# A change to a kernel

A Trainium2 kernel in Tile for eight cores. Each change is traced through the code before it is run; then its result is given, and at the end why.

## The inputs

From the reference program:

~~~python
kernel_name = 'mk_cond_resid_d4_seqx_r2_d6897f'
~~~

The reference program's inputs, by name, type and shape, before any split over the cores:

~~~text
x: bfloat16 [32, 128, 2048]
cond_128: bfloat16 [32, 128]
fside_S_0: bfloat16 [128]
L0_cond_weight: bfloat16 [128, 32, 9]
L0_cond_c_weight: bfloat16 [128, 128]
L1_cond_W0: bfloat16 [128, 128]
L1_cond_b0: bfloat16 [128]
L1_cond_W1: bfloat16 [128, 128]
L1_cond_b1: bfloat16 [128]
L1_cond_W2: bfloat16 [128, 8]
L1_cond_b2: bfloat16 [8]
L1_cond_weight: bfloat16 [8, 128, 128, 1]
L1_cond_bias_k: bfloat16 [8, 128]
L2_cond_weight: bfloat16 [128, 32, 9]
L2_cond_c_weight: bfloat16 [128, 128]
L3_cond_W0: bfloat16 [128, 128]
L3_cond_b0: bfloat16 [128]
L3_cond_W1: bfloat16 [128, 128]
L3_cond_b1: bfloat16 [128]
L3_cond_W2: bfloat16 [128, 8]
L3_cond_b2: bfloat16 [8]
L3_cond_weight: bfloat16 [8, 128, 128, 1]
L3_cond_bias_k: bfloat16 [8, 128]
~~~

## The kernel

This version passes the check below.

~~~python
import math
from concourse import mybir
from concourse.libnrt import PhysicalAddress, logical_to_physical_core_id
from concourse.masks import make_identity
from concourse.replica_groups import get_dma_mask_from_physical
ALL = ("core_a", "core_b", "hbm")
ET = mybir.EngineType
ACT = mybir.ActivationFunctionType
OP = mybir.AluOpType
BF = mybir.dt.bfloat16
F32 = mybir.dt.float32
P, L, K, NS, NE = 128, 2048, 9, 4, 8
PAD = 4
def input_shard_spec():
    return {"x": (ALL, None, None), "cond_128": (ALL, None)}
def rep(ap, n):
    return ap.unsqueeze(1).broadcast_to([ap.shape[0], n, ap.shape[1]])
def kernel(tc, ins, outs):
    nc = tc.nc
    out = outs[0]
    H = 64
    N = 256
    U = 2 * N
    NU = L // U
    with (
        tc.sbuf_pool(name="const", bufs=1) as cp,
        tc.sbuf_pool(name="work", bufs=2) as wp,
        tc.psum_pool(name="psum", bufs=6) as pp,
    ):
        def ps():
            return pp.tile([P, 512], F32, name="ps", tag="ps")
        def tiny(n):
            return pp.tile([P, 512], F32, name="small", tag="small", bufs=2)[:, 0:n]
        def sb(shape, dt, name):
            return cp.tile(shape, dt, name=name)
        condT = sb([P, NS], BF, "condT")
        W0, W1, W2, b0, b1, b2, Wn, bkz, wn, cw = ({} for _ in range(10))
        for l in (1, 3):
            W0[l] = sb([P, P], BF, f"W0_{l}")
            W1[l] = sb([P, P], BF, f"W1_{l}")
            W2[l] = sb([P, NE], BF, f"W2_{l}")
            b0[l] = sb([P, 1], BF, f"b0_{l}")
            b1[l] = sb([P, 1], BF, f"b1_{l}")
            b2[l] = sb([P, NE], BF, f"b2_{l}")
            Wn[l] = sb([P, 8, P], BF, f"Wn_{l}")
            bkz[l] = sb([P, P], BF, f"bkz_{l}")
        for l in (0, 2):
            wn[l] = sb([P, 32 * K], BF, f"wn_{l}")
            cw[l] = sb([P, P], BF, f"cw_{l}")
        fs = sb([P, 1], BF, "fs")
        xs = [sb([P, L + 2 * PAD], BF, f"x{s}") for s in range(NS)]
        x2 = [sb([P, L + 2 * PAD], BF, f"x2_{s}") for s in range(2)]
        mine = [t[:, PAD : PAD + L] for t in xs]
        xin = ins["x"]
        def col(ap):
            return ap.unsqueeze(1)
        def xload(q, s, a, b):
            q.dma_start(out=xs[s][:, PAD + a : PAD + b], in_=xin[s, :, a:b])
        def wl(q, l, name, t):
            src = ins[f"L{l}_cond_{name}"]
            if name in ("W0", "W1", "W2"):
                q.dma_start(out=t[l][:], in_=src[:, :])
            elif name in ("b0", "b1"):
                q.dma_start(out=t[l][:], in_=col(src[:]))
            elif name == "b2":
                q.dma_start(out=t[l][0:1, :], in_=src[:].unsqueeze(0))
            elif name == "weight":
                q.dma_start(out=t[l][:].rearrange("p a i -> p (a i)"), in_=src[:, :, :, :].rearrange("k (h a) i u -> (k h) (a i u)", a=8))
            else:
                q.dma_start(out=t[l][:].rearrange("(k r) o -> k r o", r=16)[:, 0, :], in_=src[:, :])
        def wnat(q, l):
            q.dma_start(out=wn[l][:], in_=ins[f"L{l}_cond_weight"][:, :, :].rearrange("o c k -> o (c k)"))
        with tc.manual_schedule(engines={ET.PE, ET.Activation, ET.DVE, ET.Pool, ET.SP}):
            sy, ac, po = nc.sync, nc.scalar, nc.gpsimd
            zero = sb([P, 512], BF, "zero")
            nc.vector.memset(zero[:], 0.0)
            for l in (1, 3):
                nc.vector.memset(b2[l][:], 0.0)
                nc.vector.memset(bkz[l][:], 0.0)
            warm = sb([P, 1], BF, "warm")
            ones = sb([P, P], BF, "ones")
            nc.vector.memset(ones[:], 1.0)
            ones16 = sb([P, P], BF, "ones16")
            nc.vector.memset(ones16[:], 1.0 / 16)
            sy.dma_start(out=condT[:], in_=ins["cond_128"][:, :].rearrange("b d -> d b"))
            wl(sy, 1, "W0", W0)
            wl(sy, 1, "b0", b0)
            wl(sy, 1, "W1", W1)
            wl(sy, 1, "W2", W2)
            wnat(sy, 0)
            xload(sy, 0, 0, 520)
            wl(sy, 1, "weight", Wn)
            wl(sy, 3, "W0", W0)
            wl(sy, 3, "b0", b0)
            wl(sy, 3, "W1", W1)
            wl(sy, 3, "W2", W2)
            wnat(sy, 2)
            sy.dma_start(out=fs[:], in_=col(ins["fside_S_0"][:]))
            xload(sy, 0, 520, 1032)
            wl(sy, 3, "weight", Wn)
            xload(sy, 0, 1032, L)
            xload(sy, 1, 0, 1032)
            xload(sy, 1, 1032, L)
            for s in (2, 3):
                xload(sy, s, 0, L)
            ac.activation(out=warm[:], in_=zero[:, 0:1], func=ACT.Gelu)
            wl(po, 1, "b1", b1)
            wl(po, 1, "b2", b2)
            ident = sb([P, P], BF, "ident")
            po.memset(ident[:], 0.0)
            po.affine_select(out=ident[:], in_=ident[:], compare_op=OP.not_equal, fill=1.0, base=0, pattern=[[-1, P]], channel_multiplier=1)
            wl(po, 3, "b1", b1)
            wl(po, 3, "b2", b2)
            for l in (0, 2):
                po.dma_start(out=cw[l][:], in_=ins[f"L{l}_cond_c_weight"][:, :])
            wl(po, 1, "bias_k", bkz)
            wl(po, 3, "bias_k", bkz)
            for t in xs + x2:
                nc.vector.memset(t[:, 0:PAD], 0.0)
                nc.vector.memset(t[:, L + PAD : L + 2 * PAD], 0.0)
            maskh = sb([P, 2], F32, "maskh")
            nc.vector.reduce_sum(out=maskh[:], in_=ident[:].rearrange("p (a h c) -> p h a c", h=2, c=32), axis=mybir.AxisListType.XY)
            identm = [sb([P, P], BF, f"identm{h}") for h in range(2)]
            for h in range(2):
                nc.vector.tensor_scalar(out=identm[h][:], in0=ident[:], scalar1=maskh[:, h : h + 1], scalar2=None, op0=OP.mult)
            pat16 = sb([P, 16], F32, "pat16")
            nc.vector.reduce_sum(out=pat16[:], in_=ident[:].rearrange("p (k r) -> p r k", r=16), axis=mybir.AxisListType.X)
            nc.vector.tensor_scalar(out=pat16[:], in0=pat16[:], scalar1=2.0, scalar2=None, op0=OP.mult)
            idents = (ident, sb([P, P], BF, "identS"))
            for h in range(2):
                nc.vector.tensor_copy(out=idents[1][:, H * h : H * h + H], in_=ident[:, H * (1 - h) : H * (1 - h) + H])
            D, pw = {}, {}
            def conv_weights(l, ts, eng):
                if l not in D:
                    D[l] = sb([P, K, H], BF, f"D{l}")
                p = ps()
                wv = wn[l][:].rearrange("o (c k) -> o k c", k=K)
                for i, t in enumerate(ts):
                    for g in range(4):
                        r = slice(32 * g, 32 * g + 32)
                        blk = identm[g % 2][:, H * (g // 2) : H * (g // 2) + H]
                        nc.tensor.matmul(p[r, H * i : H * i + H], lhsT=wv[:, t, :], rhs=blk, start=True, stop=t != PAD)
                    if t == PAD:
                        for g in range(4):
                            r = slice(32 * g, 32 * g + 32)
                            blk = identm[g % 2][:, H * (g // 2) : H * (g // 2) + H]
                            nc.tensor.matmul(p[r, H * i : H * i + H], lhsT=ident[:, r], rhs=blk, start=False, stop=True)
                o = D[l][:, ts[0] : ts[-1] + 1, :].rearrange("p t o -> p (t o)")
                (eng.copy if eng is ac else eng.tensor_copy)(out=o, in_=p[:, 0 : H * len(ts)])
            cb = {}
            def conv_bias_T():
                p = tiny(2 * P)
                t = sb([P, 2 * P], BF, "cwT")
                for i, l in enumerate((0, 2)):
                    nc.tensor.matmul(p[:, i * P : i * P + P], lhsT=cw[l][:], rhs=ident[:], start=True, stop=True)
                ac.copy(out=t[:], in_=p)
                return t
            def conv_bias(t):
                p = tiny(2 * NS)
                c = sb([P, 2 * NS], BF, "cb")
                for i in range(2):
                    nc.tensor.matmul(p[:, i * NS : i * NS + NS], lhsT=t[:, i * P : i * P + P], rhs=condT[:], start=True, stop=True)
                    cb[2 * i] = c[:, i * NS : i * NS + NS]
                ac.activation(out=c[:], in_=p, func=ACT.Identity, bias=fs[:])
            hid, attp, sel, epart = {}, {}, {}, {}
            rs, W2rep, b2rep, zz = {}, {}, {}, {}
            def mlp0(l):
                p = tiny(NS)
                nc.tensor.matmul(p[:, 0:NS], lhsT=W0[l][:], rhs=condT[:], start=True, stop=True)
                hid[l, 0] = sb([P, NS], BF, f"h0_{l}")
                ac.activation(out=hid[l, 0][:], in_=p[:, 0:NS], func=ACT.Gelu, bias=b0[l][:])
            def mlp1(l):
                p = tiny(NS)
                nc.tensor.matmul(p[:, 0:NS], lhsT=W1[l][:], rhs=hid[l, 0][:], start=True, stop=True)
                hid[l, 1] = sb([P, NS], BF, f"h1_{l}")
                ac.activation(out=hid[l, 1][:], in_=p[:, 0:NS], func=ACT.Gelu, bias=b1[l][:])
            def rep16(l):
                for d, t, nm in ((W2rep, W2, "W2rep"), (b2rep, b2, "b2rep")):
                    d[l] = sb([P, P], BF, f"{nm}{l}")
                    nc.vector.tensor_copy(out=d[l][:].rearrange("p (k h) -> p k h", h=16), in_=t[l][:].unsqueeze(2).broadcast_to([P, NE, 16]))
            def mlp2(l):
                p, pz = tiny(NS * NE), tiny(NS)
                for n in range(NS):
                    nc.tensor.matmul(p[:, n * NE : (n + 1) * NE], lhsT=hid[l, 1][:, n : n + 1].broadcast_to([P, P]), rhs=W2[l][:], start=n == 0, stop=False)
                nc.tensor.matmul(p[:, 0 : NS * NE], lhsT=ones[:], rhs=rep(b2[l][:], NS), start=False, stop=True)
                nc.tensor.matmul(pz[:, 0:NS], lhsT=W2rep[l][:], rhs=hid[l, 1][:], start=True, stop=False)
                nc.tensor.matmul(pz[:, 0:NS], lhsT=b2rep[l][:], rhs=ones[:, 0:NS], start=False, stop=True)
                mx = sb([P, NS], F32, f"mx_{l}")
                nc.vector.reduce_max(out=mx[:], in_=p[:, 0 : NS * NE].rearrange("p (n k) -> p n k", n=NS), axis=mybir.AxisListType.X)
                z = sb([P, NS], F32, f"z_{l}")
                nc.vector.tensor_sub(out=z[:], in0=pz[:, 0:NS], in1=mx[:])
                zz[l] = z
            def mlp3(l):
                z = zz[l]
                ac.activation(out=z[:], in_=z[:], func=ACT.Tanh, scale=-0.5)
                nc.vector.tensor_scalar(out=z[:], in0=z[:], scalar1=1.0, scalar2=None, op0=OP.add)
                nc.vector.reciprocal(out=z[:], in_=z[:])
                sel[l] = sb([P, NS, 16], BF, f"sel_{l}")
                nc.vector.scalar_tensor_tensor(out=sel[l][:], in0=z[:].unsqueeze(2).broadcast_to([P, NS, 16]), scalar=-0.5, in1=rep(pat16[:], NS), op0=OP.add, op1=OP.mult)
                epart[l] = sb([P, NS], BF, f"ep_{l}")
                nc.vector.tensor_scalar(out=epart[l][:], in0=z[:], scalar1=-0.5, scalar2=2.0, op0=OP.add, op1=OP.mult)
            pa, AT, aggb = {}, {}, {}
            def agg_mm(l):
                pa[l] = [ps(), ps()]
                pS = tiny(NS)
                AT[l] = [sb([P, NS, P], BF, f"AT{l}_{v}") for v in range(2)]
                for a in range(8):
                    nc.tensor.matmul(pa[l][0][:, 64 * a : 64 * a + 64], lhsT=Wn[l][:, a, :], rhs=sel[l][:], start=True, stop=True)
                nc.tensor.matmul(pS[:, 0:NS], lhsT=ones16[:], rhs=epart[l][:], start=True, stop=True)
                for a in range(8):
                    for h in range(2):
                        nc.tensor.matmul(pa[l][1][H * h : H * h + H, 64 * a : 64 * a + 64], lhsT=Wn[l][:, a, H * (1 - h) : H * (1 - h) + H], rhs=sel[l][:], start=True, stop=True)
                rs[l] = sb([P, NS], F32, f"rs_{l}")
                nc.vector.reciprocal(out=rs[l][:], in_=pS[:, 0:NS])
            def agg_fin(eng, l, s, v, src):
                eng.scalar_tensor_tensor(
                    out=AT[l][v][:, s, :].rearrange("p (h a) -> p h a", a=8),
                    in0=src,
                    scalar=rs[l][:, s : s + 1],
                    in1=idents[v][:].rearrange("p (h a) -> p h a", a=8),
                    op0=OP.mult,
                    op1=OP.add,
                )
            def agg_evac0(l):
                for v in range(2):
                    agg_fin(nc.vector, l, 0, v, pa[l][v][:].rearrange("p (a n h) -> p n h a", a=8, n=NS)[:, 0])
            def agg_raw(l, v):
                raw = sb([P, NS - 1, 16, 8], F32, f"raw{l}_{v}")
                ac.copy(out=raw[:].rearrange("p n h a -> p a n h"), in_=pa[l][v][:].rearrange("p (a n h) -> p a n h", a=8, n=NS)[:, :, 1:, :])
                pa[l][v] = raw
            def agg_rest_pool(l):
                for v in range(2):
                    raw = pa[l][v][:].rearrange("p n h a -> p n (h a)")
                    po.tensor_mul(out=raw, in0=raw, in1=rs[l][:, 1:].unsqueeze(2).broadcast_to([P, NS - 1, P]))
                    po.tensor_add(out=AT[l][v][:, 1:, :], in0=raw, in1=rep(idents[v][:], NS - 1))
            def agg_rest_dve(l, s):
                for v in range(2):
                    agg_fin(nc.vector, l, s, v, pa[l][v][:, s - 1])
            def agg_att(l):
                attp[l] = sb([P, NS], BF, f"attp_{l}")
                nc.vector.tensor_mul(out=attp[l][:], in0=epart[l][:], in1=rs[l][:])
            def agg_bias(l, ss):
                a, n = ss[0], len(ss)
                p = tiny(n)
                nc.tensor.matmul(p[:, 0:n], lhsT=bkz[l][:], rhs=attp[l][:, a : a + n], start=True, stop=False)
                for i, s in enumerate(ss):
                    nc.tensor.matmul(p[:, i : i + 1], lhsT=AT[l][0][:, s, :], rhs=cb[l - 1][:, s : s + 1], start=False, stop=i == n - 1)
                t = sb([P, n], F32, f"aggb{l}_{a}")
                nc.vector.tensor_copy(out=t[:], in_=p[:, 0:n])
                for i, s in enumerate(ss):
                    aggb[l, s] = t[:, i : i + 1]
            y = {}
            def span(l, u):
                if l < 2:
                    return u * U, N
                a = u * U - 8 if u else 0
                b = u * U + U - 8 if u < NU - 1 else L
                return a, (b - a) // 2
            def conv_mm(l, q, ts=range(K)):
                s, u = divmod(q, NU)
                if 0 in ts:
                    y[l, q] = [ps(), ps()]
                banks = y[l, q]
                src = xs[s] if l == 0 else x2[s % 2]
                c0, n = span(l, u)
                for t in ts:
                    for g in range(2):
                        r = slice(H * g, H * g + H)
                        for j in range(2):
                            c = c0 + j * n + t
                            nc.tensor.matmul(banks[g][H * j : H * j + H, 0:n], lhsT=D[l][r, t, :], rhs=src[r, c : c + n], start=t == 0, stop=t == K - 1)
            def conv_evac(l, q):
                banks = y[l, q]
                n = span(l, q % NU)[1]
                t = wp.tile([P, 2, N + 4], BF, name=f"y{l}", bufs=4)
                ac.copy(out=t[:, 0, 0:n], in_=banks[0][:, 0:n])
                nc.vector.tensor_copy(out=t[:, 1, 0:n], in_=banks[1][:, 0:n])
                y[l, q] = t
            def mix(l, q, bias=None):
                s, u = divmod(q, NU)
                t = y.pop((l - 1, q))
                c0, n = span(l, u)
                banks = [ps(), ps()]
                for g in range(2):
                    for j in range(2):
                        r = slice(H * j, H * j + H)
                        for h in range(2):
                            o = slice(H * h, H * h + H)
                            nc.tensor.matmul(banks[j][o, 0:n], lhsT=AT[l][0 if g == j else 1][r, s, o], rhs=t[r, g, 0:n], start=g == 0, stop=g == 1)
                if bias:
                    agg_bias(l, bias)
                dst = x2[s % 2][:, PAD + c0 : PAD + c0 + 2 * n] if l == 1 else mine[s][:, c0 : c0 + 2 * n]
                ac.activation(out=dst[:, 0:n], in_=banks[0][:, 0:n], func=ACT.Identity, bias=aggb[l, s])
                nc.vector.tensor_scalar(out=dst[:, n : 2 * n], in0=banks[1][:, 0:n], scalar1=aggb[l, s], scalar2=None, op0=OP.add)
            rest = list(range(1, NS))
            def warm_up(n, w):
                p = ps()
                for _ in range(n):
                    nc.tensor.matmul(p[:, 0:w], lhsT=zero[:, 0:P], rhs=zero[:, 0:w], start=True, stop=True)
            def convs(l, q, a, b):
                conv_mm(l, q, range(a, b))
                if b == K:
                    conv_evac(l, q)
            warm_up(5, 512)
            mlp0(1)
            warm_up(3, 256)
            mlp1(1)
            warm_up(3, 256)
            rep16(1)
            mlp2(1)
            conv_weights(0, range(0, 4), ac)
            mlp3(1)
            conv_weights(0, range(4, 9), ac)
            convs(0, 0, 0, 4)
            mlp0(3)
            agg_mm(1)
            agg_evac0(1)
            agg_att(1)
            convs(0, 0, 4, 9)
            mlp1(3)
            rep16(3)
            cwT = conv_bias_T()
            agg_raw(1, 0)
            conv_weights(2, range(0, 4), ac)
            conv_weights(2, range(4, 9), nc.vector)
            conv_bias(cwT)
            mlp2(3)
            mlp3(3)
            mix(1, 0, [0])
            agg_raw(1, 1)
            agg_rest_pool(1)
            convs(0, 1, 0, 4)
            convs(2, 0, 0, 4)
            agg_mm(3)
            agg_evac0(3)
            agg_att(3)
            convs(2, 0, 4, 9)
            convs(0, 1, 4, 9)
            agg_raw(3, 0)
            agg_raw(3, 1)
            mix(3, 0, [0])
            convs(0, 2, 0, 5)
            mix(1, 1)
            convs(0, 2, 5, 9)
            nq = NS * NU
            for q in range(1, nq):
                convs(2, q, 0, 9)
                if q + 1 < nq:
                    mix(1, q + 1)
                if q + 2 < nq:
                    convs(0, q + 2, 0, 5)
                mix(3, q)
                if q + 2 < nq:
                    convs(0, q + 2, 5, 9)
                if q < NS:
                    agg_rest_dve(3, q)
                if q == 1:
                    agg_bias(1, rest)
                if q == 3:
                    agg_bias(3, [1])
                if q == 5:
                    agg_bias(3, [2, 3])
        pieces = [(s, span(2, u)[0], 2 * span(2, u)[1]) for s in range(NS) for u in range(NU)]
        recv = cp.tile([P, NS, 7, L], BF, name="recv")
        outv = out[:, :, :].rearrange("(r s) c l -> s c r l", r=8)
        sets = ((1, 2, 3), (4, 5, 6, 7))
        with tc.collective(replica_groups=[list(range(8))], shared_outs=[recv[:]], sems=2 * len(pieces)) as cc:
            for arm in tc.SwitchCoreId(engines=[ET.Pool, ET.SP], n=128):
                rank = arm.logical % 8
                base = arm.logical - rank
                phys = [logical_to_physical_core_id(base + r, 0) for r in range(8)]
                inc = [bin(get_dma_mask_from_physical(phys[r], phys[0])).count("1") for r in range(8)]
                if rank == 0:
                    cc.wait_entry_barrier(synchronizes=[recv[:]])
                    def own(i):
                        s, c, w = pieces[i]
                        nc.sync.dma_start(out=outv[s, :, 0, c : c + w], in_=mine[s][:, c : c + w])
                    for i, (s, c, w) in enumerate(pieces):
                        sl = slice(c, c + w)
                        own(i)
                        for k, rs in enumerate(sets):
                            a, b = rs[0], rs[-1] + 1
                            cc.wait_inc(cc.sems[2 * i + k], sum(inc[r] for r in rs), acquire=[recv[:, s, a - 1 : b - 1, sl]])
                            nc.sync.dma_start(out=outv[s, :, a:b, sl], in_=recv[:, s, a - 1 : b - 1, sl])
                else:
                    k = 0 if rank in sets[0] else 1
                    tgt = PhysicalAddress.from_phys(phys[0])
                    mask = get_dma_mask_from_physical(arm.pa.phys, phys[0])
                    for i, (s, c, w) in enumerate(pieces):
                        sl = slice(c, c + w)
                        cc.remote_dma(recv[:, s, rank - 1, sl], mine[s][:, sl], remote_sem=cc.sems[2 * i + k], pid=tgt.pnc, routing_id=tgt.rid, dma_engine_mask=mask)
~~~

## The check

Each version is built for the chip and then run in the instruction-level simulator with its race detector on. The run must end, and the outputs must be finite and agree with the reference within bounds. A version can fail by a data race, a semaphore race, a deadlock, NaN or inf, wrong values, a read of memory that it has not written, or a refusal by the build. The simulator fills memory that was never written with NaN and refuses most reads of bytes that still belong to an earlier tile. Tile gives a tile its slot at its first write; tiles of one tag take their slots in the order in which the code first writes them, while other ready work may be reordered; a deadlock over slots is found when the kernel is built. The race detector takes semaphore waits and drains, with what follows from them, as order. Queue order serves between TensorE's matmuls and transposes, except in the row-tile case below; on another engine it does not order a compute instruction's write after an earlier compute instruction's read, whatever the distance. It also counts as data races, when nothing orders them, two engines on one PSUM bank and 32-partition quadrant, reads included; two matmuls from different row tiles of one tiling mode into one bank and quadrant; and two Pool instructions in which different Q7 cores both read or both write the same 16 partitions, the cores being counted from each operand's start partition. A wait on an engine's compute instruction covers its earlier compute instructions. Most reads of SBUF or PSUM bytes last written under another tensor's name are refused, padding included.

## Change 1, to the kernel above

~~~diff
--- before.py
+++ after.py
@@ -125,10 +125,7 @@
                 nc.vector.tensor_scalar(out=identm[h][:], in0=ident[:], scalar1=maskh[:, h : h + 1], scalar2=None, op0=OP.mult)
             pat16 = sb([P, 16], F32, "pat16")
             nc.vector.reduce_sum(out=pat16[:], in_=ident[:].rearrange("p (k r) -> p r k", r=16), axis=mybir.AxisListType.X)
-            nc.vector.tensor_scalar(out=pat16[:], in0=pat16[:], scalar1=2.0, scalar2=None, op0=OP.mult)
             idents = (ident, sb([P, P], BF, "identS"))
-            for h in range(2):
-                nc.vector.tensor_copy(out=idents[1][:, H * h : H * h + H], in_=ident[:, H * (1 - h) : H * (1 - h) + H])
             D, pw = {}, {}
             def conv_weights(l, ts, eng):
                 if l not in D:
@@ -163,7 +160,7 @@
                     cb[2 * i] = c[:, i * NS : i * NS + NS]
                 ac.activation(out=c[:], in_=p, func=ACT.Identity, bias=fs[:])
             hid, attp, sel, epart = {}, {}, {}, {}
-            rs, W2rep, b2rep, zz = {}, {}, {}, {}
+            rs, zz = {}, {}
             def mlp0(l):
                 p = tiny(NS)
                 nc.tensor.matmul(p[:, 0:NS], lhsT=W0[l][:], rhs=condT[:], start=True, stop=True)
@@ -174,17 +171,15 @@
                 nc.tensor.matmul(p[:, 0:NS], lhsT=W1[l][:], rhs=hid[l, 0][:], start=True, stop=True)
                 hid[l, 1] = sb([P, NS], BF, f"h1_{l}")
                 ac.activation(out=hid[l, 1][:], in_=p[:, 0:NS], func=ACT.Gelu, bias=b1[l][:])
-            def rep16(l):
-                for d, t, nm in ((W2rep, W2, "W2rep"), (b2rep, b2, "b2rep")):
-                    d[l] = sb([P, P], BF, f"{nm}{l}")
-                    nc.vector.tensor_copy(out=d[l][:].rearrange("p (k h) -> p k h", h=16), in_=t[l][:].unsqueeze(2).broadcast_to([P, NE, 16]))
+            def rep16(t):
+                return t[:].unsqueeze(2).broadcast_to([P, NE, 16])
             def mlp2(l):
                 p, pz = tiny(NS * NE), tiny(NS)
                 for n in range(NS):
                     nc.tensor.matmul(p[:, n * NE : (n + 1) * NE], lhsT=hid[l, 1][:, n : n + 1].broadcast_to([P, P]), rhs=W2[l][:], start=n == 0, stop=False)
                 nc.tensor.matmul(p[:, 0 : NS * NE], lhsT=ones[:], rhs=rep(b2[l][:], NS), start=False, stop=True)
-                nc.tensor.matmul(pz[:, 0:NS], lhsT=W2rep[l][:], rhs=hid[l, 1][:], start=True, stop=False)
-                nc.tensor.matmul(pz[:, 0:NS], lhsT=b2rep[l][:], rhs=ones[:, 0:NS], start=False, stop=True)
+                nc.tensor.matmul(pz[:, 0:NS], lhsT=rep16(W2[l]), rhs=hid[l, 1][:], start=True, stop=False)
+                nc.tensor.matmul(pz[:, 0:NS], lhsT=rep16(b2[l]), rhs=ones[:, 0:NS], start=False, stop=True)
                 mx = sb([P, NS], F32, f"mx_{l}")
                 nc.vector.reduce_max(out=mx[:], in_=p[:, 0 : NS * NE].rearrange("p (n k) -> p n k", n=NS), axis=mybir.AxisListType.X)
                 z = sb([P, NS], F32, f"z_{l}")
@@ -198,7 +193,7 @@
                 sel[l] = sb([P, NS, 16], BF, f"sel_{l}")
                 nc.vector.scalar_tensor_tensor(out=sel[l][:], in0=z[:].unsqueeze(2).broadcast_to([P, NS, 16]), scalar=-0.5, in1=rep(pat16[:], NS), op0=OP.add, op1=OP.mult)
                 epart[l] = sb([P, NS], BF, f"ep_{l}")
-                nc.vector.tensor_scalar(out=epart[l][:], in0=z[:], scalar1=-0.5, scalar2=2.0, op0=OP.add, op1=OP.mult)
+                nc.vector.tensor_scalar(out=epart[l][:], in0=z[:], scalar1=-0.5, scalar2=None, op0=OP.add)
             pa, AT, aggb = {}, {}, {}
             def agg_mm(l):
                 pa[l] = [ps(), ps()]
@@ -306,9 +301,10 @@
             warm_up(3, 256)
             mlp1(1)
             warm_up(3, 256)
-            rep16(1)
             mlp2(1)
             conv_weights(0, range(0, 4), ac)
+            for h in range(2):
+                nc.vector.tensor_copy(out=idents[1][:, H * h : H * h + H], in_=ident[:, H * (1 - h) : H * (1 - h) + H])
             mlp3(1)
             conv_weights(0, range(4, 9), ac)
             convs(0, 0, 0, 4)
@@ -316,16 +312,15 @@
             agg_mm(1)
             agg_evac0(1)
             agg_att(1)
+            mlp1(3)
+            agg_raw(1, 0)
             convs(0, 0, 4, 9)
-            mlp1(3)
-            rep16(3)
+            mlp2(3)
             cwT = conv_bias_T()
-            agg_raw(1, 0)
+            mlp3(3)
             conv_weights(2, range(0, 4), ac)
             conv_weights(2, range(4, 9), nc.vector)
             conv_bias(cwT)
-            mlp2(3)
-            mlp3(3)
             mix(1, 0, [0])
             agg_raw(1, 1)
             agg_rest_pool(1)
~~~

### Trace

1. The hunks in order.
   - Hunk 1 drops the doubling of `pat16` [P,16] and the two copies that fill `idents[1]` (`identS`) from the set-up.
   - Hunk 2 drops the dictionaries `W2rep` and `b2rep`.
   - Hunk 3 makes `rep16` a pure view [P, 8, 16] with step 0 in its last dim. `mlp2` feeds it as `lhsT` to the two `pz` matmuls.
   - Hunk 4 drops the factor 2.0 from `epart`.
   - Hunk 5 removes the call `rep16(1)` and puts the `identS` copies between `conv_weights(0, range(0, 4), ac)` and `mlp3(1)`.
   - Hunk 6 moves `mlp1(3)` and `agg_raw(1, 0)` before `convs(0, 0, 4, 9)`, puts `mlp2(3)` before `conv_bias_T`, and puts `mlp3(3)` before `conv_weights(2, ...)`. It touches PSUM tags `ps` (6) and `small` (2).

2. Does dropping the doubling change values? `sel` is (z - 0.5) * pat16, now half of before. `epart` is (z - 0.5), also half. In `agg_mm`, `pS` sums `epart` against `ones16`, so it halves, and `rs` = 1/pS doubles. `agg_fin` uses pa * rs, where pa is linear in `sel`: half times double. `agg_rest_pool` multiplies the raw copy by the same `rs`. `attp` is epart * rs, half times double again. No other line reads `pat16`, `sel` or `epart`. Halving is exact in bf16 and fp32 short of subnormals. Had only one of the two factors gone, the product would have been off by 2; both went, so the ratio stands.

3. Is 1/(1 + tanh) - 0.5 still what is wanted? z holds tanh(-v/2); 1/(1 + tanh(-v/2)) = (1 + e^v)/2, so minus 0.5 gives e^v/2. That is half an exponential, and normalisation removes the half. The sum `pS` is positive, so the reciprocal is finite.

4. `rep16` as stationary operand: who writes the bytes? `W2[l]` comes whole by DMA. `b2[l]` is zeroed by `nc.vector.memset(b2[l][:], 0.0)`, then row 0 is loaded. The old code copied the same bytes, and the `p` matmuls in `mlp2` read them too. The column order is k outer, h inner: column 16k+h reads element k, which is what the old `"p (k h) -> p k h"` copy stored. For k=0, columns 0..15; k=3, 48..63; k=7, 112..127. The values of `pz` are unchanged, and bf16 to bf16 lost nothing before.

5. Is that operand legal? Dim 0 is the partition with 128 rows and one row step; the later dims step 1 (count 8) and 0 (count 16), inside the row. By the Trainium skill's SBUF page, partitions come from dim 0 alone and later dims are element steps, so nothing crosses partitions. The size is 128 stationary columns, the maximum. A step-0 stationary operand already occurs in `hid[l, 1][:, n : n + 1].broadcast_to([P, P])`, though that has only one free dim. A multi-dim free pattern occurs on the moving side in `rhs=sel[l][:]`, [P,4,16] into a flat 64-column output. For a two-dim free pattern as `lhsT` no printed line serves as a precedent; whether the builder counts its columns as the product is not printed. The ISA's operand form holds up to four dims, so the encoding has room. This stays a residual build risk and no shown fault.

6. Leftover names: `W2rep` and `b2rep` were read only in `mlp2`, and both reads are replaced. Both calls `rep16(1)` and `rep16(3)` are gone, so no call passes an integer to the new `rep16(t)`. `zz` and `rs` still exist at kernel level. The later `for k, rs in enumerate(sets)` reuse of `rs` is inside `kernel` after all scheduling calls, inside the Switch arm, as before.

7. `identS` moved: first reader? `agg_fin` with v=1 reads `idents[1]`, first in `agg_evac0(1)`, which is called after `agg_mm(1)`, after the moved copies. The next reader is `agg_rest_pool`, later still. The matmuls of `conv_weights` use `ident` and `identm`, never `identS`. Each copy covers 64 columns, h=0 and h=1 together 128, so every byte is written under its own name. On DVE the copies sit between `tensor_sub` in `mlp2(1)` and the `tensor_scalar` of `mlp3(1)`; the former writes `z`, which the copies do not touch. The copies have one SBUF input each, all from partition 0, so the quadrant hang of the Vector page does not arise. Tile supplies the waits for the reads.

8. Slots of tag `small`, two of them, in first-write order: t1 `mlp0(1)`, t2 `mlp1(1)`, t3 and t4 `mlp2(1)`, t5 `mlp0(3)`, t6 `pS`, t7 `mlp1(3)`, t8 and t9 `mlp2(3)`, t10 `conv_bias_T`, t11 `conv_bias`, t12 `agg_bias(1,[0])`. Could PE stall for ever?
   - t7 needs t5 back: the ACT Gelu for `h0_3` frees it, and on ACT nothing before it waits on PE work after t7.
   - t8 needs t6 back: DVE `reciprocal` into `rs[1]`, before `agg_evac0`. t9 needs t7 back: the ACT Gelu for `h1_3`, which precedes `agg_raw(1,0)`.
   - t10 needs `p` of t8 read by `reduce_max`. Before that, DVE has `agg_evac0(1)`, `agg_att(1)` and the `conv_evac(0,0)` half, all fed by PE work already issued before `mlp2(3)`.
   - t11 needs `pz` read by `tensor_sub`, which follows `reduce_max`. t12 needs t10 freed by the ACT copy of `cwT`.
   
   Every freeing reader depends only on earlier PE work; no cycle.

9. Slots of tag `ps`, six: `y[0,0]` takes two in `convs(0,0,0,4)`, `agg_mm(1)` two more, live 4. `agg_raw(1,0)` frees `pa[1][0]` after `agg_evac0` has read it; `convs(0,0,4,9)` evacuates `y`. Then `conv_weights(2)` takes two and `mix(1,0)` two, with `pa[1][1]` still held until `agg_raw(1,1)`: at most 5 on those calls, 6 even if nothing of `y` were back when the first weight tile is written. Those waiting on ACT or DVE are served by evacuations earlier in each queue. No block.

10. `agg_raw(1,0)` earlier: is its bank shared with a writer or reader? ACT reads `pa[1][0]` while DVE `agg_evac0` v=0 reads the same bank and quadrants, a collision if unordered. Both are traced on one tile, and Tile's bank tracker serialises two engines on one bank. `agg_evac0` still precedes and uses the PSUM tile, as `pa[l][v] = raw` is set afterwards. `agg_rest_pool` reads `raw` later. The open conv groups in `y[0,0]` sit in other banks, so starts in t7 cannot clear their bits.

11. `mlp3(3)` early: needs `zz[3]`, set by `mlp2(3)` two calls before. The ACT Tanh waits for DVE `tensor_sub`; DVE then waits for Tanh. `agg_mm(3)` reads `sel[3]` and `Wn[3]` far later. `conv_bias` still precedes `mix(1, 0, [0])`, which reads `cb[0]`. `mlp1(3)` reads `hid[3,0]` from `mlp0(3)`, and `b1[3]` by DMA. The order of DMA loads is untouched.

12. Weighing. Arithmetic cancels exactly, slots drain in order, and moved reads follow their writers. The riskiest new access is `lhsT=rep16(W2[l])`, a two-dim free pattern with step 0 as stationary operand; the line `hid[l, 1][:, n : n + 1].broadcast_to([P, P])` closes the step-0 part, and the count 8 x 16 = 128 the rest, short of an unseen builder rule. The forecast is a pass, with a refusal by the build as the next most likely result.

Verdict before the run: it passes the check (chance of passing: 86 in 100).

### Result

The version was refused by the build.

~~~text
AssertionError: matmul: the stationary operand (lhsT) lowers to [[8, 128], [1, 8], [0, 16]], which must be a [K, M] pattern with exactly one free dimension (got 3 dims including the partition dim); slice or rearrange lhsT so its free dims merge (the compiler back end: "RHS AP can only have one free dimension")
~~~

## Trying a fix

The message prints the pattern that `lhsT=rep16(W2[l])` lowers to: partition row step 8 with count 128, then free dims [1, 8] and [0, 16]. `W2[l]` has NE = 8 columns, and the view repeats each 16 times; steps 1 and 0 cannot merge, while a stationary operand may have one free dimension. Trace step 5 left this risk open. Hunk 3 set it off, and `rep16(b2[l])` has the same shape. The repair must give both `pz` matmuls 128 columns in one run. The view works as a DVE input, so `rep16` copies it into a [P, P] tile where `mlp2` asks for it. Making the copies there follows the moved `mlp2(3)` and needs no separate calls or dictionaries.

~~~diff
--- before.py
+++ after.py
@@ -172,6 +172,8 @@
                 hid[l, 1] = sb([P, NS], BF, f"h1_{l}")
                 ac.activation(out=hid[l, 1][:], in_=p[:, 0:NS], func=ACT.Gelu, bias=b1[l][:])
-            def rep16(t):
-                return t[:].unsqueeze(2).broadcast_to([P, NE, 16])
+            def rep16(t, name):
+                r = sb([P, P], BF, name)
+                nc.vector.tensor_copy(out=r[:].rearrange("p (k h) -> p k h", h=16), in_=t[:].unsqueeze(2).broadcast_to([P, NE, 16]))
+                return r[:]
             def mlp2(l):
                 p, pz = tiny(NS * NE), tiny(NS)
@@ -179,6 +181,6 @@
                     nc.tensor.matmul(p[:, n * NE : (n + 1) * NE], lhsT=hid[l, 1][:, n : n + 1].broadcast_to([P, P]), rhs=W2[l][:], start=n == 0, stop=False)
                 nc.tensor.matmul(p[:, 0 : NS * NE], lhsT=ones[:], rhs=rep(b2[l][:], NS), start=False, stop=True)
-                nc.tensor.matmul(pz[:, 0:NS], lhsT=rep16(W2[l]), rhs=hid[l, 1][:], start=True, stop=False)
-                nc.tensor.matmul(pz[:, 0:NS], lhsT=rep16(b2[l]), rhs=ones[:, 0:NS], start=False, stop=True)
+                nc.tensor.matmul(pz[:, 0:NS], lhsT=rep16(W2[l], f"W2rep{l}"), rhs=hid[l, 1][:], start=True, stop=False)
+                nc.tensor.matmul(pz[:, 0:NS], lhsT=rep16(b2[l], f"b2rep{l}"), rhs=ones[:, 0:NS], start=False, stop=True)
                 mx = sb([P, NS], F32, f"mx_{l}")
                 nc.vector.reduce_max(out=mx[:], in_=p[:, 0 : NS * NE].rearrange("p (n k) -> p n k", n=NS), axis=mybir.AxisListType.X)
~~~

Each `lhsT` is now a contiguous [128, 128] tile, with step 1 and count 128. The four tiles are those that the passing kernel held, so space is no new risk. The copies wait for loads and earlier DVE work, which depends only on earlier PE work, so no cycle arises. The moved calls and the cancelled factor 2 could hide a second fault, but their counts hold. A pass is likely. Chance of passing: 92 in 100.

The patched version passed the check.

The run confirms that the build accepts the flattened `lhsT` tiles and that the rest of change 1 passes with them; it was not run on a chip. The patch cures the fault. It gives up the removal of the DVE copies, though not the moved calls or the dropped factors. In `mlp2(3)` the copies follow the DVE half of `conv_evac(0, 0)`; a place before `convs(0, 0, 4, 9)` was also open. No hunk was tested alone.

## Why change 1 failed

The rule comes from the build: a stationary operand may have one free dimension after merging. A total of 128 columns does not meet it, for one step cannot say "repeat each element 16 times". Before the change, `W2rep` and `b2rep` protected these lines: DVE read the broadcast view as an input and laid it out flat, so the matmuls read plain [K, M] tiles.

On a chip. The build refuses this version, so no program exists and nothing reaches a chip.

The trace in hindsight. Step 5 is where it went wrong. It saw that "no printed line serves as a precedent" for a two-dimensional free pattern as `lhsT`, then set this aside because "The ISA's operand form holds up to four dims". That argument rests on the general operand layout, which does not show that the stationary operand may use all of it. Step 12 then called the matter closed, "short of an unseen builder rule", by `hid[l, 1][:, n : n + 1].broadcast_to([P, P])`, a pattern with one free dimension, and by the product 128. The moving-side example `rhs=sel[l][:]` is no real case of a multi-dimensional pattern either: that tile is contiguous, so its free dimensions merge; `rep(b2[l][:], NS)` is one that does not.

The printed code pointed the other way. Every stationary operand of the passing kernel has one free dimension, `wv[:, t, :]` and `Wn[l][:, a, :]` among them, while views with more appear as `rhs`. The patched version keeps to that.

Step 9 puts its count of six loosely: with nothing of `y` back, two banks of `y[0, 0]` and two of `pa[1]` make the first weight tile the fifth at most, and the second weight tile the sixth. `mix(1, 0, [0])` reads the evacuated `t`, so its two banks do not come on top of both banks of `y`. The step's "No block" stands.

To carry over. When a change replaces a materialised stationary operand by a broadcast view, lower the view to [step, count] pairs and check that its free dimensions merge into one; a legal column count does not settle it.
